# A change to a kernel

A Trainium2 kernel in raw Bass. Each change is traced through the code before it is run; then its result is given, and at the end why.

## The inputs

From the reference program:

~~~python
kernel_name = 'mk_seq_preln_d1_jaxref_r8_30cbd6'
_drawn_inputs = setup_inputs
def setup_inputs(seed: int=0):
    np.random.seed(seed)
    _w = jnp.asarray
    def _L0_attn_setup():
        import jax, jax.numpy as jnp
        import numpy as np
        DIM = 128
        B, N = (8, 512)
        EPS = 1e-06
        key = jax.random.key(seed)
        k1, k2, k3, k4 = jax.random.split(key, 4)
        x = jax.random.normal(k1, (B, N, DIM), dtype=jnp.float32)
        s = 1.0 / np.sqrt(DIM)
        W_qkv = jax.random.uniform(k2, (3 * DIM, DIM), jnp.float32, -s, s)
        W_out = jax.random.uniform(k3, (DIM, DIM), jnp.float32, -s, s)
        b_out = jax.random.uniform(k4, (DIM,), jnp.float32, -s, s)
        return {'x': x, 'W_qkv': W_qkv, 'W_out': W_out, 'b_out': b_out}
    _L0_attn_in = _L0_attn_setup()
    def _L0_ffn_setup():
        import math
        import jax, jax.numpy as jnp
        from jax import lax
        import numpy as np
        E = 16
        K = 2
        CF = 1.25
        key = jax.random.key(seed)
        k0, k1, k2, k3, k4 = jax.random.split(key, 5)
        B, S, D, H = (2, 256, 128, 128)
        scale = 0.02
        return {'x': jax.random.normal(k0, (B, S, D), dtype=jnp.float32), 'router_w': jax.random.normal(k1, (D, E), dtype=jnp.float32) * scale, 'gate_w': jax.random.normal(k2, (E, D, H), dtype=jnp.float32) * scale, 'up_w': jax.random.normal(k3, (E, D, H), dtype=jnp.float32) * scale, 'down_w': jax.random.normal(k4, (E, H, D), dtype=jnp.float32) * scale}
    _L0_ffn_in = _L0_ffn_setup()
    _d = {'L0_attn_x': _L0_attn_in['x'], 'L0_attn_W_qkv': _L0_attn_in['W_qkv'], 'L0_attn_W_out': _L0_attn_in['W_out'], 'L0_attn_b_out': _L0_attn_in['b_out'], 'L0_ffn_router_w': _L0_ffn_in['router_w'], 'L0_ffn_gate_w': _L0_ffn_in['gate_w'], 'L0_ffn_up_w': _L0_ffn_in['up_w'], 'L0_ffn_down_w': _L0_ffn_in['down_w']}
    _x0 = _d['L0_attn_x']
    _d['L0_attn_x'] = jax.random.normal(jax.random.fold_in(jax.random.key(seed), 1), (16, 256, 128), dtype=_x0.dtype)
    del _x0
    return _d
def setup_inputs(seed=0):
    import zlib
    import numpy as np
    out = dict(_drawn_inputs(seed))
    spreads = {}
    factors = {'L0_ffn_router_w': 8.0, 'L0_ffn_gate_w': 8.0, 'L0_ffn_up_w': 8.0, 'L0_ffn_down_w': 8.0}
    for name, (base, spread) in spreads.items():
        noise = np.random.default_rng([zlib.crc32(name.encode()), seed]).standard_normal(out[name].shape)
        drawn = base * np.exp(spread * noise) if base else spread * noise
        out[name] = jnp.asarray(drawn.astype(out[name].dtype))
    for name, factor in factors.items():
        out[name] = (out[name] * factor).astype(out[name].dtype)
    return out
~~~

## The kernel

This version passes the check below. Parts that the changes do not touch are left out, as marked.

~~~python
import concourse.bass as bass
from concourse import mybir
from concourse.alu_op_type import AluOpType as ALU
from contextlib import ExitStack
def linear_attention_moe(nc, x, w_qkv, w_out, b_out, router_w, gate_w, up_w, down_w,
                         xbuf, y2, out):
    F32, BF16 = mybir.dt.float32, mybir.dt.bfloat16
    I32, U32 = mybir.dt.int32, mybir.dt.uint32
    ACT = mybir.ActivationFunctionType
    AX = mybir.AxisListType.X
    P = 128
    NB, N, D = x.shape
    TB = N // P
    NT = NB * TB
    E = router_w.shape[1]
    K = 2
    CAP = -(-NB * N * K * 5 // (E * 4))
    BLK = 256
    A = BLK // P
    MAXB = -(-K * CAP // BLK)
    PITCH = MAXB * BLK + BLK
    SPARE = E * PITCH
    U = 4
    MINTURNS = 3
    SPARES = MINTURNS * U - CAP * K // BLK
    DROPPED = SPARE + SPARES * BLK
    MAXN = K * NB * N // BLK + E
    MAXN += -MAXN % U
    NTOK = NB * N
    W = D + 4
    FIRST, TOKEN = D, D + 1
    R = 4
    FIRSTS = (0, 1, 4, 8, 12, 16)
    MAGIC = float(0x5f3759df)
    ATT_EPS, LN_EPS = 1e-6, 1e-5
    with ExitStack() as ctx:
        def sb(name, shape, dt=F32):
            return ctx.enter_context(nc.sbuf_tensor(name, shape, dt))
        def sem(name):
            return ctx.enter_context(nc.semaphore(name))
        banks = [ctx.enter_context(nc.psum_tensor(f"bank{i}", [P, 512], F32)) for i in range(8)]
# ... lines 42 to 56 left out
        before = sb("before", [P, P], BF16)
# ... lines 58 to 76 left out
        wts = sb("wts", [P, NT, K])
        st1 = sb("st1", [P, NT, 6])
        st2 = sb("st2", [P, R, TB, 6])
        mv1 = sb("mv1", [P, NT, 2])
        rs1 = sb("rs1", [P, NT])
        nb1 = sb("nb1", [P, NT])
        nw1 = sb("nw1", [P, 3, NT])
        nw1_i = sb("nw1_i", [P, NT], I32)
        mv2 = sb("mv2", [P, R, TB, 2])
        rs2 = sb("rs2", [P, R * TB])
        nb2 = sb("nb2", [P, R * TB])
        nw2 = sb("nw2", [P, 3, R * TB])
        nw2_i = sb("nw2_i", [P, R * TB], I32)
        xn = sb("xn", [P, R, TB, D])
        xnT = sb("xnT", [P, R, N])
        qk = sb("qk", [P, R, 2 * N])
        gs = sb("gs", [P, R, 2 * D + 1])
        den = sb("den", [P, R, TB])
        zz = sb("zz", [P, R, TB])
        xf = sb("xf", [P, R, TB, W])
        xfT = sb("xfT", [P, R, N])
        lmax = sb("lmax", [P, R, TB])
        lsub = sb("lsub", [P, R, TB, E])
        ex = sb("ex", [P, R, TB, E])
# ... lines 101 to 134 left out
        second = sb("second", [P, U, A])
        dst = sb("dst", [P, U, A], U32)
        G = 4
# ... lines 138 to 143 left out
        d_spare = sem("d_spare")
        c_tail = sem("c_tail")
        c_pool = sem("c_pool")
        c_dve = sem("c_dve")
        c_w = sem("c_w")
        c_wc = sem("c_wc")
        names = ("st1 ag1 nb1 newton nb2 xn T cT QK qr qk G gT M ms O den zz xb x1 st2 ag2 xf T2 cT2 R lmax lsub ex "
                 "mx ix esum rec wraw oh s1 s2 rank rsel p1 pos psel red kept slotk slots tags").split()
        S = {n: sem("a_" + n) for n in names}
        d_sc = [sem(f"d_sc{i}") for i in range(R)]
        t_names = "cnt_ps cnt cnt2 tail more nblk cum skip done blocks eblk skipped skips tables"
        T = {n: sem("t_" + n) for n in t_names.split()}
        d_tail = sem("d_tail")
# ... lines 157 to 159 left out
        B = {n: sem("b_" + n) for n in b_names}
# ... lines 161 to 163 left out
        d_out = sem("d_out")
        def need(eng, s, n):
            if not (isinstance(n, int) and n <= 0):
                eng.wait_ge(s, n)
# ... lines 168 to 171 left out
        XQ = NT // 4
        def run(steps, order):
            for s in steps:
                for stage, lag in order:
                    if 0 <= s - lag < NB:
                        stage(s - lag)
        STEPS = range(-3, NB + 5)
        def write_tails(eng, half):
            eng.wait_ge(T["tail"], 1)
            for e in range(half, E, 2):
                r = eng.value_load(tail_i[0:1, e:e + 1], min_val=e * PITCH, max_val=e * PITCH + K * CAP)
                eng.dma_start(xbuf[bass.ds(r, BLK), :].rearrange("(p a) w -> p a w", a=A),
                              tailrows[:, :, :]).then_inc(d_tail, 16)
        @block.sync
        def _(sp):
            sp.dma_start(xs[:, 0:XQ, :], x_t[:, 0:XQ, :]).then_inc(d_x[0], 16)
            sp.dma_start(wqkv_sb[:, :, :], w_qkv.rearrange("(c p) d -> p c d", p=P)).then_inc(d_w, 16)
            sp.dma_start(wout_sb[:, :], w_out).then_inc(d_w, 16)
            sp.dma_start(rw_sb[:, :], router_w).then_inc(d_w, 16)
            sp.dma_start(brow[0:1, :], b_out.rearrange("(a d) -> a d", a=1)).then_inc(d_w, 16)
            for i in range(1, 4):
                sp.dma_start(xs[:, i * XQ:(i + 1) * XQ, :], x_t[:, i * XQ:(i + 1) * XQ, :]).then_inc(d_x[i], 16)
            sp.dma_start(gu_sb[:, 0:E, 0:D], gate_w.rearrange("e d h -> d e h")).then_inc(d_gu, 16)
            sp.dma_start(gu_sb[:, 0:E, D:2 * D], up_w.rearrange("e d h -> d e h")).then_inc(d_gu, 16)
            sp.dma_start(dn_sb[:, 0:E, :], down_w.rearrange("e h d -> h e d")).then_inc(d_dn, 16)
            sp.wait_ge(c_pool, 2)
            sp.wait_ge(c_tail, 2)
            for i in range(SPARES):
                sp.dma_start(xbuf[SPARE + i * BLK:SPARE + (i + 1) * BLK, :].rearrange("(p a) w -> p a w", a=A),
                             tailrows[:, :, :]).then_inc(d_spare, 16)
            sp.dma_start(y2.rearrange("(p r) d -> p r d", p=P),
                         zeros[:, :].unsqueeze(1).to_broadcast([P, K * NTOK // P, D])).then_inc(d_zero, 16)
            write_tails(sp, 0)
            sp.wait_ge(T["tables"], 1)
            turns = sp.value_load(turns_i[0:1, 0:1], min_val=0, max_val=MAXN // U - MINTURNS) + MINTURNS
            sp.wait_ge(d_spare, 16 * SPARES)
            sp.wait_ge(d_tail, 16 * E)
            for i in range(4):
                sp.wait_ge(d_sc[i], 4 * NT * K)
            def load(b, u, again):
                if again:
                    sp.wait_ge(B["xeT_ps"], b - U + 1)
                    sp.wait_ge(B["dst"], b - U + 1)
                    r = sp.value_load(row_i[0:1, bass.ds(b, 1)], min_val=0, max_val=DROPPED - BLK)
                else:
                    r = sp.value_load(row_i[0:1, b:b + 1], min_val=0, max_val=DROPPED - BLK)
                sp.dma_start(xe[:, u, :, :].rearrange("p a w -> p (a w)"),
                             xbuf[bass.ds(r, BLK), :].rearrange("(p a) w -> p (a w)", a=A)).then_inc(d_xe[u], 16)
            for u in range(U):
                load(u, u, False)
            with sp.Fori(1, turns) as i:
                for u in range(U):
                    load(U * i + u, u, True)
            sp.wait_ge(y_all, 1)
            for g in range(NT // G):
                sp.dma_start(yg[:, 0, G * g:G * g + G, :], y2_t[:, G * g:G * g + G, :]).then_inc(d_yg[g], 16)
            for g in range(NT // G):
                sp.wait_ge(f_out, G * (g + 1))
                sp.dma_start(out_t[:, G * g:G * g + G, :], xa[:, G * g:G * g + G, :]).then_inc(d_out, 16)
            sp.wait_ge(d_out, 16 * (NT // G))
        @block.gpsimd
        def _(pool):
            nc.gpsimd.memset(zeros[:, :], 0.0).then_inc(c_pool, 1)
            nc.gpsimd.memset(tailrows[:, :, :], 0.0).then_inc(c_pool, 1)
            nc.gpsimd.memset(ident[:, :], 0.0).then_inc(c_pool, 1)
            nc.gpsimd.memset(tri_f[:, :], 1.0).then_inc(c_pool, 1)
            nc.gpsimd.iota(iota_i[:, 0, :], pattern=[[1, E]], base=0, channel_multiplier=0).then_inc(c_pool, 1)
            nc.gpsimd.iota(iota_i[:, 1, :], pattern=[[PITCH, E]], base=0, channel_multiplier=0).then_inc(c_pool, 1)
            nc.gpsimd.iota(tok_i[:, :], pattern=[[P, NT]], base=0, channel_multiplier=1).then_inc(c_pool, 1)
            nc.gpsimd.iota(blk_i[:, :], pattern=[[1, MAXN]], base=0, channel_multiplier=0).then_inc(c_pool, 1)
            nc.gpsimd.iota(steps_i[:, :], pattern=[[BLK, MAXB]], base=0, channel_multiplier=0).then_inc(c_pool, 1)
            pool.wait_ge(c_pool, 9)
            nc.gpsimd.memset(tailrows[:, :, FIRST:FIRST + 1], -1.0).then_inc(c_tail, 1)
            nc.gpsimd.memset(tailrows[:, :, TOKEN:TOKEN + 1], float(K * NTOK)).then_inc(c_tail, 1)
            nc.gpsimd.affine_select(out=ident[:, :], in_=ident[:, :], compare_op=ALU.not_equal, fill=1.0,
                                    base=0, pattern=[[-1, P]], channel_multiplier=1).then_inc(c_pool, 1)
            nc.gpsimd.affine_select(out=tri_f[:, :], in_=tri_f[:, :], compare_op=ALU.is_gt, fill=0.0,
                                    base=0, pattern=[[1, P]], channel_multiplier=-1).then_inc(c_pool, 1)
            def scatter_rows(c):
                def stage(g):
                    if c == 0:
                        pool.wait_ge(S["slots"], g + 1)
                        pool.wait_ge(S["tags"], g + 1)
                    j = c // K
                    col = (TB * g + j) * K + c % K
                    nc.gpsimd.indirect_dma_start(
                        out=xbuf, out_offset=bass.IndirectOffsetOnAxis(ap=slots[:, col:col + 1], axis=0),
                        in_=xf[:, g % R, j, :], in_offset=None,
                        bounds_check=SPARE - 1, oob_is_err=False).then_inc(d_sc[g % R], 16)
                return stage
            run(STEPS, [(scatter_rows(c), 3) for c in range(TB * K)])
            pool.wait_ge(T["tables"], 1)
            turns = pool.value_load(turns_i[0:1, 0:1], min_val=0, max_val=MAXN // U - MINTURNS) + MINTURNS
            pool.wait_ge(d_zero, 16)
            def scatter(b, u):
                pool.wait_ge(B["dst"], b + 1)
                pool.sem_inc(B["seen_ye"], 1)
                pool.wait_ge(B["ye"], b + 1)
                pool.sem_inc(B["seen_ye"], 1)
                for a in range(A):
                    nc.gpsimd.indirect_dma_start(
                        out=y2, out_offset=bass.IndirectOffsetOnAxis(ap=dst[:, u, a:a + 1], axis=0),
                        in_=ye[:, u, a, :], in_offset=None,
                        bounds_check=K * NTOK - 1, oob_is_err=False).then_inc(d_ye[u], 16)
            with pool.Fori(0, turns) as i:
                for u in range(U):
                    scatter(U * i + u, u)
            for u in range(U):
                pool.wait_ge(d_ye[u], 16 * A * turns)
                pool.sem_inc(B["seen_ye"], 1)
            pool.sem_inc(y_all, 1)
        @block.scalar
        def _(act):
# ... lines 285 to 291 left out
            def cast(name, src, g, out, psum):
                act.wait_ge(S[src], g + 1)
                nc.scalar.activation(out, psum, ACT.Copy).then_inc(S[name], 1)
            def xn_of(q):
                act.wait_ge(S["nb1"], next(c for c in range(1, len(FIRSTS)) if q < FIRSTS[c]))
                for j in range(TB):
                    t = TB * q + j
                    ins = nc.scalar.activation(xn[:, q % R, j, :], xs[:, t, :], ACT.Identity,
                                               bias=nb1[:, t:t + 1], scale=rs1[:, t:t + 1])
                ins.then_inc(S["xn"], 1)
            def xnT_copy(q):
                cast("cT", "T", q, xnT[:, q % R, :], banks[0][:, 0:N])
            def relu(q):
                act.wait_ge(S["QK"], q + 1)
                nc.scalar.activation(qk[:, q % R, :], banks[1][:, :], ACT.Relu).then_inc(S["qr"], 1)
            def relu_eps(q):
                act.wait_ge(S["qr"], q + 1)
                nc.scalar.activation(qk[:, q % R, :], qk[:, q % R, :], ACT.Identity, bias=eps_col[:, :]).then_inc(S["qk"], 1)
            def g_copy(q):
                cast("gT", "G", q, gs[:, q % R, 0:D + 1], banks[2][:, 0:D + 1])
            def m_copy(q):
                cast("ms", "M", q, gs[:, q % R, D + 1:], banks[3][:, 0:D])
            def xf_of(g):
                act.wait_ge(S["nb2"], g + 1)
                if g >= R:
                    act.wait_ge(d_sc[g % R], 16 * TB * K * (g // R))
                for j in range(TB):
                    r = g % R * TB + j
                    ins = nc.scalar.activation(xf[:, g % R, j, 0:D], xa[:, TB * g + j, :], ACT.Identity,
                                               bias=nb2[:, r:r + 1], scale=rs2[:, r:r + 1])
                ins.then_inc(S["xf"], 1)
            def xfT_copy(g):
                cast("cT2", "T2", g, xfT[:, g % R, :], banks[5][:, 0:N])
            def exponent(g):
                act.wait_ge(S["lsub"], g + 1)
                nc.scalar.activation(ex[:, g % R, :, :], lsub[:, g % R, :, :], ACT.Exp).then_inc(S["ex"], 1)
            def tags(g):
                act.wait_ge(S["ix"], g + 1)
                nc.scalar.activation(xf[:, g % R, :, FIRST], tix[:, g % R, :, 0], ACT.Copy)
                nc.scalar.activation(xf[:, g % R, :, TOKEN], tok_f[:, TB * g:TB * g + TB], ACT.Copy).then_inc(S["tags"], 1)
            act.wait_ge(c_dve, 16)
            run(STEPS, [(xfT_copy, 3), (g_copy, 1), (relu, 0), (m_copy, 1), (exponent, 3), (relu_eps, 0), (xnT_copy, -1),
                        (tags, 3), (xf_of, 2), (xn_of, -3)])
            write_tails(act, 1)
            act.wait_ge(T["tables"], 1)
            turns = act.value_load(turns_i[0:1, 0:1], min_val=0, max_val=MAXN // U - MINTURNS) + MINTURNS
            def xeT_copy(b, u):
                act.wait_ge(B["xeT_ps"], b + 1)
                nc.scalar.activation(xeT[:, u % 2, :], banks[u % 2][:, 0:A * P], ACT.Copy).then_inc(B["xeT"], 1)
            def silu(b, u):
                act.wait_ge(B["gu_ps"], b + 1)
                nc.scalar.activation(sg[:, u % 2, :], banks[2 + u % 2][:, 0:A * P], ACT.Silu).then_inc(B["sg"], 1)
            def y_copy(b, u, turn):
                act.wait_ge(B["y_ps"], b + 1)
                if turn is not None:
                    act.wait_ge(d_ye[u], 16 * A * turn)
                nc.scalar.activation(ye[:, u, :, :], banks[4 + u % 2][:, 0:A * D].rearrange("p (a d) -> p a d", a=A),
                                     ACT.Copy).then_inc(B["ye"], 1)
# ... lines 350 to 357 left out
            y_copy(1, 1, None)
            def turn(i, first):
                for u in range(U):
                    xeT_copy(U * i + u, u)
                    silu(U * i + u - 1, (u - 1) % U)
                    y_copy(U * i + u - 2, (u - 2) % U, i if u >= 2 else None if first else i - 1)
# ... lines 364 to 368 left out
            y_copy(U * turns - 1, U - 1, turns - 1)
            act.wait_ge(y_all, 1)
            for g in range(NT // G):
                act.dma_start(yg[:, 1, G * g:G * g + G, :], y2_t[:, NT + G * g:NT + G * g + G, :]).then_inc(d_yg[g], 16)
        @block.vector
        def _(dve):
            dve.wait_ge(c_pool, 11)
            nc.vector.tensor_copy(before[:, :], tri_f[:, :]).then_inc(c_dve, 1)
            nc.vector.memset(ones_bf[:, :], 1.0).then_inc(c_dve, 1)
            nc.vector.memset(ones_row[:, :], 1.0).then_inc(c_dve, 1)
            nc.vector.memset(ones_col[:, :], 1.0).then_inc(c_dve, 1)
            nc.vector.memset(eps_col[:, :], ATT_EPS).then_inc(c_dve, 1)
            nc.vector.tensor_copy(iota_e[:, :], iota_i[:, 0, :]).then_inc(c_dve, 1)
            nc.vector.tensor_copy(base_e[:, :], iota_i[:, 1, :]).then_inc(c_dve, 1)
            nc.vector.tensor_copy(tok_f[:, :], tok_i[:, :]).then_inc(c_dve, 1)
            nc.vector.tensor_copy(blk_f[:, :], blk_i[:, :]).then_inc(c_dve, 1)
            nc.vector.tensor_scalar(blkrow_f[:, :], blk_i[:, :], float(BLK), None, ALU.mult).then_inc(c_dve, 1)
            nc.vector.memset(xf[:, :, :, W - 2:W], 0.0).then_inc(c_dve, 1)
            nc.vector.tensor_copy(steps_f[:, :], steps_i[:, :]).then_inc(c_dve, 1)
            nc.vector.memset(seen[:, 0, 0, :, :], 0.0).then_inc(c_dve, 1)
            nc.vector.memset(gu_sb[:, E, :], 0.0).then_inc(c_dve, 1)
            nc.vector.memset(dn_sb[:, E, :], 0.0).then_inc(c_dve, 1)
            nc.vector.memset(onesE[:, :], 1.0).then_inc(c_dve, 1)
            dve.wait_ge(c_dve, 16)
            dve.wait_ge(c_wc, 1)
            newtons = 0
            def newton(mv, nw, nw_i, rs, c):
                ve, a, b, y = nw[:, 0, c], nw[:, 1, c], nw[:, 2, c], rs[:, c]
                ops = [lambda: nc.vector.tensor_scalar(ve, mv, LN_EPS, None, ALU.add),
                       lambda: nc.vector.tensor_scalar(nw_i[:, c], ve.bitcast(I32), 1, None, ALU.logical_shift_right),
                       lambda: nc.vector.tensor_scalar(y.bitcast(I32), nw_i[:, c], -1.0, MAGIC, ALU.mult, ALU.add)]
                for _ in range(3):
                    ops += [lambda: nc.vector.tensor_tensor(a, y, y, ALU.mult),
                            lambda: nc.vector.scalar_tensor_tensor(out=b, in0=a, scalar=-0.5, in1=ve, op0=ALU.mult, op1=ALU.mult),
                            lambda: nc.vector.scalar_tensor_tensor(out=y, in0=b, scalar=1.5, in1=y, op0=ALU.add, op1=ALU.mult)]
                return ops
            after = {}
            def newton_step(chain, op):
                nonlocal newtons
                need(dve, S["newton"], after.get(chain, 0))
                op().then_inc(S["newton"], 1)
                newtons += 1
                after[chain] = newtons
            def first_layernorm(c):
                t0, t1 = TB * FIRSTS[c], TB * FIRSTS[c + 1]
                for i in range(4):
                    if t0 <= i * XQ < t1 or i == t0 // XQ:
                        dve.wait_ge(d_x[i], 16)
                for t in range(t0, t1):
                    ins = nc.vector.bn_stats(st1[:, t, :], xs[:, t, :])
                ins.then_inc(S["st1"], 1)
                dve.wait_ge(S["st1"], c + 1)
                for t in range(t0, t1):
                    ins = nc.vector.bn_aggr(mv1[:, t, :], st1[:, t, :])
                ins.then_inc(S["ag1"], 1)
                dve.wait_ge(S["ag1"], c + 1)
                for op in newton(mv1[:, t0:t1, 1], nw1, nw1_i, rs1, slice(t0, t1)):
                    newton_step(("first", c), op)
                dve.wait_ge(S["newton"], newtons)
                nc.vector.scalar_tensor_tensor(out=nb1[:, t0:t1], in0=mv1[:, t0:t1, 0], scalar=-1.0, in1=rs1[:, t0:t1],
                                               op0=ALU.mult, op1=ALU.mult).then_inc(S["nb1"], 1)
            def second_deviation(k):
                def stage(g):
                    if k == 0:
                        dve.wait_ge(S["ag2"], g + 1)
                    r = g % R
                    newton_step(("second", g), newton(mv2[:, r, :, 1], nw2, nw2_i, rs2, slice(r * TB, r * TB + TB))[k])
                return stage
            def nb_of(g):
                r = g % R
                dve.wait_ge(S["newton"], after["second", g])
                nc.vector.scalar_tensor_tensor(out=nb2[:, r * TB:r * TB + TB], in0=mv2[:, r, :, 0], scalar=-1.0,
                                               in1=rs2[:, r * TB:r * TB + TB], op0=ALU.mult, op1=ALU.mult).then_inc(S["nb2"], 1)
            def add_bias(c):
                dve.wait_ge(d_x[c], 16)
                nc.vector.tensor_tensor(xa[:, c * XQ:(c + 1) * XQ, :], xs[:, c * XQ:(c + 1) * XQ, :],
                                        bias_bc[:, :].unsqueeze(1).to_broadcast([P, XQ, D]), ALU.add).then_inc(S["xb"], 1)
            def attention_sums(q):
                return banks[4][:, 0:TB * (D + 1)].rearrange("p (t d) -> p t d", t=TB)
            def den_of(q):
                dve.wait_ge(S["O"], q + 1)
                nc.vector.tensor_scalar(den[:, q % R, :], attention_sums(q)[:, :, 0], ATT_EPS, None, ALU.add).then_inc(S["den"], 1)
            def zz_of(q):
                dve.wait_ge(S["den"], q + 1)
                nc.vector.reciprocal(zz[:, q % R, :], den[:, q % R, :]).then_inc(S["zz"], 1)
            def x1_of(q):
                dve.wait_ge(S["zz"], q + 1)
                if q % (NB // 4) == 0:
                    dve.wait_ge(S["xb"], q // (NB // 4) + 1)
                for j in range(TB):
                    t = TB * q + j
                    ins = nc.vector.scalar_tensor_tensor(out=xa[:, t, :], in0=attention_sums(q)[:, j, 1:], scalar=zz[:, q % R, j:j + 1],
                                                         in1=xa[:, t, :], op0=ALU.mult, op1=ALU.add)
                ins.then_inc(S["x1"], 1)
            def st2_of(q):
                dve.wait_ge(S["x1"], q + 1)
                for j in range(TB):
                    ins = nc.vector.bn_stats(st2[:, q % R, j, :], xa[:, TB * q + j, :])
                ins.then_inc(S["st2"], 1)
            def ag2_of(q):
                dve.wait_ge(S["st2"], q + 1)
                for j in range(TB):
                    ins = nc.vector.bn_aggr(mv2[:, q % R, j, :], st2[:, q % R, j, :])
                ins.then_inc(S["ag2"], 1)
            def logits():
                return banks[6][:, 0:TB * E].rearrange("p (t e) -> p t e", t=TB)
            def lmax_of(g):
                dve.wait_ge(S["R"], g + 1)
                nc.vector.reduce_max(lmax[:, g % R, :], logits(), AX).then_inc(S["lmax"], 1)
            def lsub_of(g):
                dve.wait_ge(S["lmax"], g + 1)
                nc.vector.tensor_tensor(lsub[:, g % R, :, :], logits(), lmax[:, g % R, :].unsqueeze(2).to_broadcast([P, TB, E]),
                                        ALU.subtract).then_inc(S["lsub"], 1)
            def top_of(g):
                dve.wait_ge(S["ex"], g + 1)
                for j in range(TB):
                    ins = nc.vector.max(top[:, g % R, j, :], ex[:, g % R, j, :])
                ins.then_inc(S["mx"], 1)
            def index_of(g):
                dve.wait_ge(S["mx"], g + 1)
                for j in range(TB):
                    ins = nc.vector.max_index(tix[:, g % R, j, :], top[:, g % R, j, :], ex[:, g % R, j, :])
                ins.then_inc(S["ix"], 1)
            def esum_of(g):
                nc.vector.reduce_sum(esum[:, g % R, :], ex[:, g % R, :, :], AX).then_inc(S["esum"], 1)
            def rsum_of(g):
                dve.wait_ge(S["esum"], g + 1)
                nc.vector.reciprocal(rsum[:, g % R, :], esum[:, g % R, :]).then_inc(S["rec"], 1)
            def wraw_of(g):
                dve.wait_ge(S["rec"], g + 1)
                nc.vector.tensor_tensor(wraw[:, g % R, :, :], top[:, g % R, :, 0:K],
                                        rsum[:, g % R, :].unsqueeze(2).to_broadcast([P, TB, K]), ALU.mult).then_inc(S["wraw"], 1)
            def onehot_of(g):
                dve.wait_ge(S["ix"], g + 1)
                nc.vector.tensor_tensor(oh[:, TB * g:TB * g + TB, :, :],
                                        iota_e[:, :].unsqueeze(1).unsqueeze(1).to_broadcast([P, TB, K, E]),
                                        tix[:, g % R, :, 0:K].unsqueeze(3).to_broadcast([P, TB, K, E]),
                                        ALU.is_equal).then_inc(S["oh"], 1)
            def seen_first(g):
                dve.wait_ge(S["oh"], g + 1)
                need(dve, S["s2"], g)
                nc.vector.tensor_tensor(seen[:, g % R, 1, :, :], seen[:, g % R, 0, :, :], oh[:, TB * g, :, :],
                                        ALU.add).then_inc(S["s1"], 1)
            def seen_second(g):
                dve.wait_ge(S["s1"], g + 1)
                nc.vector.tensor_tensor(seen[:, (g + 1) % R, 0, :, :], seen[:, g % R, 1, :, :], oh[:, TB * g + 1, :, :],
                                        ALU.add).then_inc(S["s2"], 1)
            def place(g):
                dve.wait_ge(S["rank"], g + 1)
                rk = banks[7][:, 0:TB * K * E].rearrange("p (t k e) -> p t k e", t=TB, k=K)
                nc.vector.tensor_tensor(sel[:, g % R, 0, :, :, :], rk, oh[:, TB * g:TB * g + TB, :, :], ALU.mult).then_inc(S["rsel"], 1)
                nc.vector.scalar_tensor_tensor(out=p1[:, g % R, :, :], in0=rk[:, :, 1, :], scalar=float(CAP),
                                               in1=base_e[:, :].unsqueeze(1).to_broadcast([P, TB, E]),
                                               op0=ALU.min, op1=ALU.add).then_inc(S["p1"], 1)
                dve.wait_ge(S["p1"], g + 1)
                nc.vector.scalar_tensor_tensor(out=pos[:, g % R, :, :], in0=rk[:, :, 0, :], scalar=float(CAP),
                                               in1=p1[:, g % R, :, :], op0=ALU.min, op1=ALU.add).then_inc(S["pos"], 1)
            def psel_of(g):
                dve.wait_ge(S["pos"], g + 1)
                nc.vector.tensor_tensor(sel[:, g % R, 1, :, :, :], pos[:, g % R, :, :].unsqueeze(2).to_broadcast([P, TB, K, E]),
                                        oh[:, TB * g:TB * g + TB, :, :], ALU.mult).then_inc(S["psel"], 1)
            def red_of(g):
                dve.wait_ge(S["rsel"], g + 1)
                dve.wait_ge(S["psel"], g + 1)
                nc.vector.reduce_sum(rank_slot[:, g % R, :, :, :], sel[:, g % R, :, :, :, :], AX).then_inc(S["red"], 1)
            def kept_of(g):
                dve.wait_ge(S["red"], g + 1)
                nc.vector.tensor_scalar(kept[:, TB * g:TB * g + TB, :], rank_slot[:, g % R, 0, :, :], float(CAP), None,
                                        ALU.is_lt).then_inc(S["kept"], 1)
            def slotk_of(g):
                dve.wait_ge(S["kept"], g + 1)
                nc.vector.scalar_tensor_tensor(out=slotk[:, g % R, :, :], in0=rank_slot[:, g % R, 1, :, :], scalar=float(-DROPPED),
                                               in1=kept[:, TB * g:TB * g + TB, :], op0=ALU.add, op1=ALU.mult).then_inc(S["slotk"], 1)
            def slots_of(g):
                dve.wait_ge(S["slotk"], g + 1)
                nc.vector.tensor_scalar(slots[:, TB * K * g:TB * K * (g + 1)],
                                        slotk[:, g % R, :, :].rearrange("p t k -> p (t k)"), float(DROPPED), None,
                                        ALU.add).then_inc(S["slots"], 1)
            def wts_of(g):
                dve.wait_ge(S["wraw"], g + 1)
                nc.vector.tensor_tensor(wts[:, TB * g:TB * g + TB, :], wraw[:, g % R, :, :], kept[:, TB * g:TB * g + TB, :], ALU.mult)
            first_layernorm(0)
            first_layernorm(1)
            n = [second_deviation(k) for k in range(12)]
            order = [(n[3], 2), (seen_second, 4), (n[4], 2), (lmax_of, 3), (n[5], 2), (lsub_of, 3), (n[6], 2), (esum_of, 4),
                     (n[7], 2), (rsum_of, 4), (n[8], 2), (wraw_of, 4), (top_of, 3), (n[9], 2), (wts_of, 4), (index_of, 3),
                     (n[10], 2), (onehot_of, 3), (n[11], 2), (seen_first, 3), (nb_of, 2), (den_of, 1), (zz_of, 1),
                     (x1_of, 1), (place, 3), (st2_of, 1), (psel_of, 3), (ag2_of, 1), (red_of, 3), (kept_of, 3),
                     (slotk_of, 3), (n[0], 1), (slots_of, 3), (n[1], 1), (n[2], 1)]
            early = {-2: (0, None), -1: (1, 2), 0: (None, 3), 1: (2, None), 2: (3, 4)}
            for s in STEPS:
                bias, firsts = early.get(s, (None, None))
                if bias is not None:
                    add_bias(bias)
                if firsts is not None:
                    first_layernorm(firsts)
                run([s], order)
            dve.wait_ge(T["cnt_ps"], 1)
            nc.vector.tensor_scalar(cnt[:, :], banks[7][:, 0:E], float(CAP), None, ALU.min).then_inc(T["cnt"], 1)
            dve.wait_ge(T["cnt"], 1)
            nc.vector.scalar_tensor_tensor(out=cnt2[:, :], in0=banks[7][:, E:2 * E], scalar=float(CAP), in1=cnt[:, :],
                                           op0=ALU.min, op1=ALU.add).then_inc(T["cnt2"], 1)
            dve.wait_ge(T["cnt2"], 1)
            nc.vector.tensor_tensor(tail_i[:, :], cnt2[:, :], base_e[:, :], ALU.add).then_inc(T["tail"], 1)
            nc.vector.tensor_tensor(more[:, :, :], cnt2[:, :].unsqueeze(2).to_broadcast([P, E, MAXB]),
                                    steps_f[:, :].unsqueeze(1).to_broadcast([P, E, MAXB]), ALU.is_gt).then_inc(T["more"], 1)
            dve.wait_ge(T["more"], 1)
            nc.vector.reduce_sum(nblk[:, :], more[:, :, :], AX).then_inc(T["nblk"], 1)
            dve.wait_ge(T["nblk"], 1)
            nc.vector.tensor_tensor_scan(cum[:, :], onesE[:, :], nblk[:, :], 0.0, ALU.mult, ALU.add).then_inc(T["cum"], 1)
            dve.wait_ge(T["cum"], 1)
            nc.vector.tensor_tensor(done[:, :, :], cum[:, :].unsqueeze(1).to_broadcast([P, MAXN, E]),
                                    blk_f[:, :].unsqueeze(2).to_broadcast([P, MAXN, E]), ALU.is_le).then_inc(T["done"], 1)
            nc.vector.tensor_scalar(skip[:, :], nblk[:, :], float(-BLK), float(PITCH), ALU.mult, ALU.add).then_inc(T["skip"], 1)
            nc.vector.tensor_scalar(blocks[:, :], cum[:, E - 1:E], float(MINTURNS * U), None, ALU.max).then_inc(T["blocks"], 1)
            dve.wait_ge(T["done"], 1)
            nc.vector.reduce_sum(eblk[:, :], done[:, :, :], AX).then_inc(T["eblk"], 1)
# ... lines 586 to 588 left out
            nc.vector.tensor_tensor(skipped[:, :, :], done[:, :, :], skip[:, :].unsqueeze(1).to_broadcast([P, MAXN, E]),
                                    ALU.mult).then_inc(T["skipped"], 1)
            dve.wait_ge(T["skipped"], 1)
            nc.vector.reduce_sum(skips[:, :], skipped[:, :, :], AX).then_inc(T["skips"], 1)
# ... lines 593 to 598 left out
            def weights(b, u, again):
                e = dve.value_load(exp_i[0:1, bass.ds(b, 1)] if again else exp_i[0:1, b:b + 1], min_val=0, max_val=E)
                if again or u >= 2:
                    dve.wait_ge(B["gu_ps"], b - 1)
                    if again:
                        dve.sem_inc(B["seen_gu"], 1)
                nc.vector.tensor_copy(guw[:, u % 2, :], gu_sb[:, bass.ds(e, 1), :].rearrange("p o h -> p (o h)")).then_inc(B["guw"], 1)
# ... lines 606 to 617 left out
            def hidden(b, u):
                dve.wait_ge(B["sg"], b + 1)
                nc.vector.tensor_tensor(hT[:, u % 2, :], sg[:, u % 2, :], banks[2 + u % 2][:, A * P:2 * A * P],
                                        ALU.mult).then_inc(B["hT"], 1)
            dve.wait_ge(d_gu, 32)
            for u in range(U):
# ... lines 624 to 633 left out
            def first_choice(j):
                if j % G == 0:
                    dve.wait_ge(d_yg[j // G], 16 * K)
                nc.vector.scalar_tensor_tensor(out=ysum[:, j % 4, :], in0=yg[:, 0, j, :], scalar=wts[:, j, 0:1],
                                               in1=xa[:, j, :], op0=ALU.mult, op1=ALU.add).then_inc(f_sum, 1)
            def second_choice(j):
                dve.wait_ge(f_sum, j + 1)
                nc.vector.scalar_tensor_tensor(out=xa[:, j, :], in0=yg[:, 1, j, :], scalar=wts[:, j, 1:2],
                                               in1=ysum[:, j % 4, :], op0=ALU.mult, op1=ALU.add).then_inc(f_out, 1)
            for j in range(0, NT, 2):
                first_choice(j)
                first_choice(j + 1)
                second_choice(j)
                second_choice(j + 1)
        @block.tensor
        def _(pe):
            mm = nc.tensor.matmul
            pe.wait_ge(c_pool, 10)
            pe.wait_ge(c_dve, 3)
            pe.wait_ge(d_w, 64)
            nc.tensor.transpose(banks[0][:, 0:D], wqkv_sb[:, 0, :], ident[:, :])
            nc.tensor.transpose(banks[0][:, D:2 * D], wqkv_sb[:, 1, :], ident[:, :])
            nc.tensor.transpose(banks[0][:, 2 * D:3 * D], wout_sb[:, :], ident[:, :])
            mm(banks[0][:, 3 * D:4 * D], ones_row[:, :], brow[:, :], start=True, stop=True).then_inc(c_w, 1)
# ... lines 658 to 660 left out
            pe.wait_ge(c_wc, 2)
            def rank_of(g):
                pe.wait_ge(S["s1"], g + 1)
                need(pe, S["rsel"], g)
                need(pe, S["pos"], g)
                r = banks[7][:, 0:TB * K * E]
                mm(r, before[:, :], oh[:, TB * g:TB * g + TB, :, :].rearrange("p t k e -> p (t k e)"), start=True, stop=False)
                mm(r, ones_bf[:, :], seen[:, g % R, :, :, :].rearrange("p t k e -> p (t k e)"), start=False, stop=True).then_inc(S["rank"], 1)
            def transposes(bank, src, name):
                for j in range(TB):
                    ins = nc.tensor.transpose(banks[bank][:, j * P:(j + 1) * P], src(j), ident[:, :])
                ins.then_inc(S[name], 1)
            def xn_transposed(q):
                pe.wait_ge(S["xn"], q + 1)
                need(pe, S["cT"], q)
                transposes(0, lambda j: xn[:, q % R, j, :], "T")
            def qk_of(q):
                pe.wait_ge(S["cT"], q + 1)
                need(pe, S["qr"], q)
                for j in range(TB):
                    mm(banks[1][:, N + j * D:N + (j + 1) * D], xnT[:, q % R, j * P:(j + 1) * P], wkT[:, :], start=True, stop=True)
                mm(banks[1][:, 0:N], wqT[:, :], xnT[:, q % R, :], start=True, stop=True).then_inc(S["QK"], 1)
            def g_of(q):
                pe.wait_ge(S["qk"], q + 1)
                need(pe, S["gT"], q)
                k = qk[:, q % R, N:].rearrange("p (t d) -> p t d", t=TB)
# ... lines 687 to 690 left out
                ins.then_inc(S["G"], 1)
            def m_of(q):
                pe.wait_ge(S["gT"], q + 1)
                need(pe, S["ms"], q)
                mm(banks[3][:, 0:D], gs[:, q % R, 0:D], wvo[:, :], start=True, stop=True).then_inc(S["M"], 1)
            def o_of(q):
                pe.wait_ge(S["ms"], q + 1)
                need(pe, S["x1"], q)
                for j in range(TB):
                    ins = mm(banks[4][:, j * (D + 1):(j + 1) * (D + 1)], qk[:, q % R, j * P:(j + 1) * P], gs[:, q % R, D:],
                             start=True, stop=True)
                ins.then_inc(S["O"], 1)
            def xf_transposed(g):
                pe.wait_ge(S["xf"], g + 1)
                need(pe, S["cT2"], g)
                transposes(5, lambda j: xf[:, g % R, j, 0:D], "T2")
            def logits_of(g):
                pe.wait_ge(S["cT2"], g + 1)
                need(pe, S["lsub"], g)
                for j in range(TB):
                    ins = mm(banks[6][:, j * E:(j + 1) * E], xfT[:, g % R, j * P:(j + 1) * P], rw_sb[:, :], start=True, stop=True)
                ins.then_inc(S["R"], 1)
            run(STEPS, [(logits_of, 3), (m_of, 1), (o_of, 1), (rank_of, 3), (g_of, 0), (xf_transposed, 2), (qk_of, -1),
                        (xn_transposed, -2)])
            pe.wait_ge(S["slots"], NB)
            pe.wait_ge(S["s2"], NB)
            mm(banks[7][:, 0:K * E], ones_bf[:, :], seen[:, NB % R, 0, :, :].rearrange("p k e -> p (k e)"),
               start=True, stop=True).then_inc(T["cnt_ps"], 1)
            pe.wait_ge(T["tables"], 1)
            pe.wait_ge(d_dn, 16)
            turns = pe.value_load(turns_i[0:1, 0:1], min_val=0, max_val=MAXN // U - MINTURNS) + MINTURNS
            def transpose_in(b, u, turn):
                pe.wait_ge(d_xe[u], 16 * turn)
                if b is not None:
                    pe.wait_ge(B["xeT"], b - 1)
                for a in range(A):
                    ins = nc.tensor.transpose(banks[u % 2][:, a * P:(a + 1) * P], xe[:, u, a, 0:D], ident[:, :])
                ins.then_inc(B["xeT_ps"], 1)
# ... lines 729 to 764 left out
_INS = ['L0_attn_x', 'L0_attn_W_qkv', 'L0_attn_W_out', 'L0_attn_b_out', 'L0_ffn_router_w',
        'L0_ffn_gate_w', 'L0_ffn_up_w', 'L0_ffn_down_w']
def kernel(**inputs):
# ... lines 768 to 773 left out
    for name in _INS:
        a = _np.ascontiguousarray(inputs[name])
        arrays[f"in_{name}_dram"] = a
        args.append(nc.dram_tensor(f"in_{name}_dram", a.shape, _mybir.dt.from_np(a.dtype), kind="ExternalInput").ap())
    f32 = _mybir.dt.float32
    D = inputs['L0_attn_x'].shape[-1]
    E, CAPK, BLK = inputs['L0_ffn_router_w'].shape[1], 1280, 256
    T = inputs['L0_attn_x'].shape[0] * inputs['L0_attn_x'].shape[1]
    rows = E * (CAPK + BLK) + 7 * BLK
    xbuf = nc.dram_tensor("expert_rows", (rows, D + 4), f32).ap()
    y2 = nc.dram_tensor("expert_results", (2 * T, D), f32).ap()
    out = nc.dram_tensor("out_0_dram", tuple(inputs['L0_attn_x'].shape), f32, kind="ExternalOutput").ap()
# ... lines 786 to 789 left out
~~~

## The check

Each version is built for the chip and then run in the instruction-level simulator with its race detector on. The run must end, and the outputs must be finite and agree with the reference within bounds. A version can fail by a data race, a semaphore race, a deadlock, NaN or inf, wrong values, a read of memory that it has not written, or a refusal by the build. The simulator fills memory that was never written with NaN and refuses most reads of bytes that still belong to an earlier tile.

## Change 1, to the kernel above

~~~diff
--- before.py
+++ after.py
@@ -29,9 +29,8 @@
     NTOK = NB * N
     W = D + 4
     FIRST, TOKEN = D, D + 1
-    R = 4
+    R = 6
     FIRSTS = (0, 1, 4, 8, 12, 16)
-    MAGIC = float(0x5f3759df)
     ATT_EPS, LN_EPS = 1e-6, 1e-5
     with ExitStack() as ctx:
         def sb(name, shape, dt=F32):
@@ -80,13 +79,12 @@
         mv1 = sb("mv1", [P, NT, 2])
         rs1 = sb("rs1", [P, NT])
         nb1 = sb("nb1", [P, NT])
-        nw1 = sb("nw1", [P, 3, NT])
-        nw1_i = sb("nw1_i", [P, NT], I32)
+        ve1 = sb("ve1", [P, NT])
         mv2 = sb("mv2", [P, R, TB, 2])
         rs2 = sb("rs2", [P, R * TB])
         nb2 = sb("nb2", [P, R * TB])
-        nw2 = sb("nw2", [P, 3, R * TB])
-        nw2_i = sb("nw2_i", [P, R * TB], I32)
+        ve2 = sb("ve2", [P, R * TB])
+        minus_half = sb("minus_half", [P, NT])
         xn = sb("xn", [P, R, TB, D])
         xnT = sb("xnT", [P, R, N])
         qk = sb("qk", [P, R, 2 * N])
@@ -147,7 +145,7 @@
         c_dve = sem("c_dve")
         c_w = sem("c_w")
         c_wc = sem("c_wc")
-        names = ("st1 ag1 nb1 newton nb2 xn T cT QK qr qk G gT M ms O den zz xb x1 st2 ag2 xf T2 cT2 R lmax lsub ex "
+        names = ("st1 ag1 nb1 ve1 rs1 ve2 rs2 nb2 xn T cT QK qr qk G gT M ms O den zz xb x1 st2 ag2 xf T2 cT2 R lmax lsub ex "
                  "mx ix esum rec wraw oh s1 s2 rank rsel p1 pos psel red kept slotk slots tags").split()
         S = {n: sem("a_" + n) for n in names}
         d_sc = [sem(f"d_sc{i}") for i in range(R)]
@@ -175,7 +173,9 @@
                 for stage, lag in order:
                     if 0 <= s - lag < NB:
                         stage(s - lag)
-        STEPS = range(-3, NB + 5)
+        STEPS = range(-1, NB + 6)
+        EARLY_FIRSTS = {-1: (0, 1), 1: (2,), 2: (3,), 4: (4,)}
+        EARLY_BIAS = {0: (0,), 2: (1,), 3: (2,), 4: (3,)}
         def write_tails(eng, half):
             eng.wait_ge(T["tail"], 1)
             for e in range(half, E, 2):
@@ -206,8 +206,8 @@
             turns = sp.value_load(turns_i[0:1, 0:1], min_val=0, max_val=MAXN // U - MINTURNS) + MINTURNS
             sp.wait_ge(d_spare, 16 * SPARES)
             sp.wait_ge(d_tail, 16 * E)
-            for i in range(4):
-                sp.wait_ge(d_sc[i], 4 * NT * K)
+            for i in range(R):
+                sp.wait_ge(d_sc[i], 16 * TB * K * len(range(i, NB, R)))
             def load(b, u, again):
                 if again:
                     sp.wait_ge(B["xeT_ps"], b - U + 1)
@@ -235,18 +235,31 @@
             nc.gpsimd.memset(tailrows[:, :, :], 0.0).then_inc(c_pool, 1)
             nc.gpsimd.memset(ident[:, :], 0.0).then_inc(c_pool, 1)
             nc.gpsimd.memset(tri_f[:, :], 1.0).then_inc(c_pool, 1)
+            nc.gpsimd.memset(minus_half[:, :], -0.5).then_inc(c_pool, 1)
             nc.gpsimd.iota(iota_i[:, 0, :], pattern=[[1, E]], base=0, channel_multiplier=0).then_inc(c_pool, 1)
             nc.gpsimd.iota(iota_i[:, 1, :], pattern=[[PITCH, E]], base=0, channel_multiplier=0).then_inc(c_pool, 1)
             nc.gpsimd.iota(tok_i[:, :], pattern=[[P, NT]], base=0, channel_multiplier=1).then_inc(c_pool, 1)
             nc.gpsimd.iota(blk_i[:, :], pattern=[[1, MAXN]], base=0, channel_multiplier=0).then_inc(c_pool, 1)
             nc.gpsimd.iota(steps_i[:, :], pattern=[[BLK, MAXB]], base=0, channel_multiplier=0).then_inc(c_pool, 1)
-            pool.wait_ge(c_pool, 9)
+            pool.wait_ge(c_pool, 10)
             nc.gpsimd.memset(tailrows[:, :, FIRST:FIRST + 1], -1.0).then_inc(c_tail, 1)
             nc.gpsimd.memset(tailrows[:, :, TOKEN:TOKEN + 1], float(K * NTOK)).then_inc(c_tail, 1)
             nc.gpsimd.affine_select(out=ident[:, :], in_=ident[:, :], compare_op=ALU.not_equal, fill=1.0,
                                     base=0, pattern=[[-1, P]], channel_multiplier=1).then_inc(c_pool, 1)
             nc.gpsimd.affine_select(out=tri_f[:, :], in_=tri_f[:, :], compare_op=ALU.is_gt, fill=0.0,
                                     base=0, pattern=[[1, P]], channel_multiplier=-1).then_inc(c_pool, 1)
+            def deviations(mv, ve, rs, names, count, c):
+                nc.gpsimd.tensor_scalar(ve[:, c], mv, LN_EPS, None, ALU.add).then_inc(S[names[0]], 1)
+                pool.wait_ge(S[names[0]], count)
+                nc.gpsimd.tensor_tensor(rs[:, c], ve[:, c], minus_half[:, c], ALU.pow).then_inc(S[names[1]], 1)
+            def first_deviations(c):
+                t0, t1 = TB * FIRSTS[c], TB * FIRSTS[c + 1]
+                pool.wait_ge(S["ag1"], c + 1)
+                deviations(mv1[:, t0:t1, 1], ve1, rs1, ("ve1", "rs1"), c + 1, slice(t0, t1))
+            def deviations_of(g):
+                pool.wait_ge(S["ag2"], g + 1)
+                r = g % R
+                deviations(mv2[:, r, :, 1], ve2, rs2, ("ve2", "rs2"), g + 1, slice(r * TB, r * TB + TB))
             def scatter_rows(c):
                 def stage(g):
                     if c == 0:
@@ -259,7 +272,10 @@
                         in_=xf[:, g % R, j, :], in_offset=None,
                         bounds_check=SPARE - 1, oob_is_err=False).then_inc(d_sc[g % R], 16)
                 return stage
-            run(STEPS, [(scatter_rows(c), 3) for c in range(TB * K)])
+            for s in STEPS:
+                for c in EARLY_FIRSTS.get(s, ()):
+                    first_deviations(c)
+                run([s], [(deviations_of, 3)] + [(scatter_rows(c), 5) for c in range(TB * K)])
             pool.wait_ge(T["tables"], 1)
             turns = pool.value_load(turns_i[0:1, 0:1], min_val=0, max_val=MAXN // U - MINTURNS) + MINTURNS
             pool.wait_ge(d_zero, 16)
@@ -330,8 +346,8 @@
                 nc.scalar.activation(xf[:, g % R, :, FIRST], tix[:, g % R, :, 0], ACT.Copy)
                 nc.scalar.activation(xf[:, g % R, :, TOKEN], tok_f[:, TB * g:TB * g + TB], ACT.Copy).then_inc(S["tags"], 1)
             act.wait_ge(c_dve, 16)
-            run(STEPS, [(xfT_copy, 3), (g_copy, 1), (relu, 0), (m_copy, 1), (exponent, 3), (relu_eps, 0), (xnT_copy, -1),
-                        (tags, 3), (xf_of, 2), (xn_of, -3)])
+            run(STEPS, [(xn_of, -1), (relu, 1), (m_copy, 2), (relu_eps, 1), (exponent, 4), (xnT_copy, 0), (xf_of, 3), (g_copy, 1),
+                        (xfT_copy, 3), (tags, 4)])
             write_tails(act, 1)
             act.wait_ge(T["tables"], 1)
             turns = act.value_load(turns_i[0:1, 0:1], min_val=0, max_val=MAXN // U - MINTURNS) + MINTURNS
@@ -372,7 +388,7 @@
                 act.dma_start(yg[:, 1, G * g:G * g + G, :], y2_t[:, NT + G * g:NT + G * g + G, :]).then_inc(d_yg[g], 16)
         @block.vector
         def _(dve):
-            dve.wait_ge(c_pool, 11)
+            dve.wait_ge(c_pool, 12)
             nc.vector.tensor_copy(before[:, :], tri_f[:, :]).then_inc(c_dve, 1)
             nc.vector.memset(ones_bf[:, :], 1.0).then_inc(c_dve, 1)
             nc.vector.memset(ones_row[:, :], 1.0).then_inc(c_dve, 1)
@@ -391,25 +407,7 @@
             nc.vector.memset(onesE[:, :], 1.0).then_inc(c_dve, 1)
             dve.wait_ge(c_dve, 16)
             dve.wait_ge(c_wc, 1)
-            newtons = 0
-            def newton(mv, nw, nw_i, rs, c):
-                ve, a, b, y = nw[:, 0, c], nw[:, 1, c], nw[:, 2, c], rs[:, c]
-                ops = [lambda: nc.vector.tensor_scalar(ve, mv, LN_EPS, None, ALU.add),
-                       lambda: nc.vector.tensor_scalar(nw_i[:, c], ve.bitcast(I32), 1, None, ALU.logical_shift_right),
-                       lambda: nc.vector.tensor_scalar(y.bitcast(I32), nw_i[:, c], -1.0, MAGIC, ALU.mult, ALU.add)]
-                for _ in range(3):
-                    ops += [lambda: nc.vector.tensor_tensor(a, y, y, ALU.mult),
-                            lambda: nc.vector.scalar_tensor_tensor(out=b, in0=a, scalar=-0.5, in1=ve, op0=ALU.mult, op1=ALU.mult),
-                            lambda: nc.vector.scalar_tensor_tensor(out=y, in0=b, scalar=1.5, in1=y, op0=ALU.add, op1=ALU.mult)]
-                return ops
-            after = {}
-            def newton_step(chain, op):
-                nonlocal newtons
-                need(dve, S["newton"], after.get(chain, 0))
-                op().then_inc(S["newton"], 1)
-                newtons += 1
-                after[chain] = newtons
-            def first_layernorm(c):
+            def first_moments(c):
                 t0, t1 = TB * FIRSTS[c], TB * FIRSTS[c + 1]
                 for i in range(4):
                     if t0 <= i * XQ < t1 or i == t0 // XQ:
@@ -421,22 +419,14 @@
                 for t in range(t0, t1):
                     ins = nc.vector.bn_aggr(mv1[:, t, :], st1[:, t, :])
                 ins.then_inc(S["ag1"], 1)
-                dve.wait_ge(S["ag1"], c + 1)
-                for op in newton(mv1[:, t0:t1, 1], nw1, nw1_i, rs1, slice(t0, t1)):
-                    newton_step(("first", c), op)
-                dve.wait_ge(S["newton"], newtons)
+            def first_offsets(c):
+                t0, t1 = TB * FIRSTS[c], TB * FIRSTS[c + 1]
+                dve.wait_ge(S["rs1"], c + 1)
                 nc.vector.scalar_tensor_tensor(out=nb1[:, t0:t1], in0=mv1[:, t0:t1, 0], scalar=-1.0, in1=rs1[:, t0:t1],
                                                op0=ALU.mult, op1=ALU.mult).then_inc(S["nb1"], 1)
-            def second_deviation(k):
-                def stage(g):
-                    if k == 0:
-                        dve.wait_ge(S["ag2"], g + 1)
-                    r = g % R
-                    newton_step(("second", g), newton(mv2[:, r, :, 1], nw2, nw2_i, rs2, slice(r * TB, r * TB + TB))[k])
-                return stage
             def nb_of(g):
                 r = g % R
-                dve.wait_ge(S["newton"], after["second", g])
+                dve.wait_ge(S["rs2"], g + 1)
                 nc.vector.scalar_tensor_tensor(out=nb2[:, r * TB:r * TB + TB], in0=mv2[:, r, :, 0], scalar=-1.0,
                                                in1=rs2[:, r * TB:r * TB + TB], op0=ALU.mult, op1=ALU.mult).then_inc(S["nb2"], 1)
             def add_bias(c):
@@ -547,22 +537,17 @@
             def wts_of(g):
                 dve.wait_ge(S["wraw"], g + 1)
                 nc.vector.tensor_tensor(wts[:, TB * g:TB * g + TB, :], wraw[:, g % R, :, :], kept[:, TB * g:TB * g + TB, :], ALU.mult)
-            first_layernorm(0)
-            first_layernorm(1)
-            n = [second_deviation(k) for k in range(12)]
-            order = [(n[3], 2), (seen_second, 4), (n[4], 2), (lmax_of, 3), (n[5], 2), (lsub_of, 3), (n[6], 2), (esum_of, 4),
-                     (n[7], 2), (rsum_of, 4), (n[8], 2), (wraw_of, 4), (top_of, 3), (n[9], 2), (wts_of, 4), (index_of, 3),
-                     (n[10], 2), (onehot_of, 3), (n[11], 2), (seen_first, 3), (nb_of, 2), (den_of, 1), (zz_of, 1),
-                     (x1_of, 1), (place, 3), (st2_of, 1), (psel_of, 3), (ag2_of, 1), (red_of, 3), (kept_of, 3),
-                     (slotk_of, 3), (n[0], 1), (slots_of, 3), (n[1], 1), (n[2], 1)]
-            early = {-2: (0, None), -1: (1, 2), 0: (None, 3), 1: (2, None), 2: (3, 4)}
             for s in STEPS:
-                bias, firsts = early.get(s, (None, None))
-                if bias is not None:
-                    add_bias(bias)
-                if firsts is not None:
-                    first_layernorm(firsts)
-                run([s], order)
+                for c in EARLY_BIAS.get(s, ()):
+                    add_bias(c)
+                for c in EARLY_FIRSTS.get(s, ()):
+                    first_moments(c)
+                for c in EARLY_FIRSTS.get(s, ()):
+                    first_offsets(c)
+                run([s], [(ag2_of, 3), (place, 5), (seen_second, 5), (esum_of, 5), (psel_of, 5), (rsum_of, 5), (red_of, 5),
+                          (wraw_of, 5), (kept_of, 5), (slotk_of, 5), (wts_of, 5), (slots_of, 5), (lmax_of, 4),
+                          (nb_of, 3), (lsub_of, 4), (den_of, 2), (top_of, 4), (zz_of, 2), (index_of, 4),
+                          (x1_of, 2), (onehot_of, 4), (seen_first, 4), (st2_of, 2)])
             dve.wait_ge(T["cnt_ps"], 1)
             nc.vector.tensor_scalar(cnt[:, :], banks[7][:, 0:E], float(CAP), None, ALU.min).then_inc(T["cnt"], 1)
             dve.wait_ge(T["cnt"], 1)
@@ -648,7 +633,7 @@
         @block.tensor
         def _(pe):
             mm = nc.tensor.matmul
-            pe.wait_ge(c_pool, 10)
+            pe.wait_ge(c_pool, 11)
             pe.wait_ge(c_dve, 3)
             pe.wait_ge(d_w, 64)
             nc.tensor.transpose(banks[0][:, 0:D], wqkv_sb[:, 0, :], ident[:, :])
@@ -710,8 +695,8 @@
                 for j in range(TB):
                     ins = mm(banks[6][:, j * E:(j + 1) * E], xfT[:, g % R, j * P:(j + 1) * P], rw_sb[:, :], start=True, stop=True)
                 ins.then_inc(S["R"], 1)
-            run(STEPS, [(logits_of, 3), (m_of, 1), (o_of, 1), (rank_of, 3), (g_of, 0), (xf_transposed, 2), (qk_of, -1),
-                        (xn_transposed, -2)])
+            run(STEPS, [(rank_of, 5), (qk_of, 1), (m_of, 2), (logits_of, 4), (xn_transposed, 0), (o_of, 2), (g_of, 1),
+                        (xf_transposed, 3)])
             pe.wait_ge(S["slots"], NB)
             pe.wait_ge(S["s2"], NB)
             mm(banks[7][:, 0:K * E], ones_bf[:, :], seen[:, NB % R, 0, :, :].rearrange("p k e -> p (k e)"),
~~~

### Trace

1. The hunks, in order.
   - `R` goes from 4 to 6 and `MAGIC` goes.
   - `nw1`, `nw1_i`, `nw2`, `nw2_i` become `ve1`, `ve2`, `minus_half`.
   - Semaphore `newton` becomes `ve1 rs1 ve2 rs2`; `d_sc` has 6 entries.
   - `STEPS` is -1..21, with tables `EARLY_FIRSTS` and `EARLY_BIAS`.
   - sync waits on 6 `d_sc` counts.
   - Pool gains one memset, deviation code, and scatter lag 5; `c_pool` thresholds are 10, 12 and 11.
   - ACT, DVE and PE orders and lags change. DVE loses Newton, and layernorm splits into `first_moments` and `first_offsets`.

2. Sizes: x is (16, 256, 128), so NB=16, TB=2, NT=32, XQ=8, K=2, E=16. Per unit of R, `xn` is 1024 B, `xnT` 1024, `qk` 2048, `gs` 1028, `xf` 1056 and `xfT` 1024, plus about 1 KiB of small tiles. Two more units add roughly 16 KiB. The large visible users (`xs` and `xa` at 16 KiB each, `yg` 32 KiB, `gu_sb` at most 17 KiB, `dn_sb` at most 8.5 KiB) leave ample room under 208 KiB, though some declarations are left out. There are five more semaphores.

3. `c_pool`: five memsets and five iotas give 10, and the Pool wait is 10. The two `affine_select` give 11 (`ident`) and 12 (`tri_f`). PE waits 11 and needs `ident`; DVE waits 12 and needs `tri_f`. `sp.wait_ge(c_pool, 2)` still covers `zeros` and `tailrows`, and `minus_half` is written before the wait for 10.

4. Are the Pool operands legal? `mv1[:, t0:t1, 1]`, `ve1`, `rs1` and `minus_half` are SBUF tiles, never PSUM. For the second norm the slice reaches R*TB=12, below the 32 columns of `minus_half`. The Trainium skill does not say whether `ALU.pow` is accepted on this engine; it is a residual risk. The value is (var+eps)^-0.5, the same quantity Newton approximated. `ve` to `rs` has its wait: `pool.wait_ge(S[names[0]], count)`.

5. First layernorm. At s=-1 DVE emits moments 0 and 1, with ag1=1 then 2. Pool emits deviations 0 and 1 and DVE then waits rs1≥1 and ≥2. No DVE offset precedes the moments that Pool needs. `xn_of(0)` at s=-1 wants nb1≥1; q=1 at s=0 wants 2; q=4 at s=3 wants 3 (emitted at s=1); q=8 at s=7 wants 4 (s=2); q=12 at s=11 wants 5 (s=4). ACT reads `rs1` written by Pool: nb1 follows DVE's rs1 wait, so the order is transitive. The bias for q=0,4,8,12 is used at s=2,6,10,14 and emitted at s=0,2,3,4.

6. Does a step deadlock? Take step s.
   - PE: `rank_of(s-5)` needs s1, rsel and pos from step s-1. `qk_of(s-1)` needs cT from s-1. `m_of(s-2)` needs gT from s-1. `logits_of(s-4)` needs cT2 and lsub from s-1. `xn_transposed(s)` needs xn from s-1. Those start freely.
   - ACT: `relu(s-1)` takes QK, `m_copy(s-2)` takes M, then `relu_eps`. `exponent(s-4)` needs DVE's lsub, and `xnT_copy(s)` takes T.
   - PE `o_of` needs ms and `g_of` needs qk, both ahead of `exponent` on ACT.
   - DVE: `ag2_of(s-3)` needs st2 of s-1; `place(s-5)` needs rank, first on PE; lmax needs R. `nb_of(s-3)` needs rs2.

7. Can Pool supply rs2? `deviations_of(s-3)` comes before this step's scatters and needs ag2, first in DVE's `run` list for the step. Pool's earlier scatters (g=s-6) need slots from DVE step s-1 and tags(s-6) from ACT step s-2. So nb2 is reached, then lsub and the exponent; top, `zz`, index, x1, onehot and `seen_first` follow. `seen_first(s-4)` needs s2≥s-4, supplied by `seen_second(s-5)` earlier in the step. PE's last item, `xf_transposed(s-3)`, needs xf; ACT's `g_copy` needs G, issued ahead of that item; `tags(s-4)` needs ix. No cycle.

8. Ends. At s=20, g=15 has lag 5, and s=21 is empty. `seen_second(15)` writes slot 16%6=4 and the count matmul reads `seen[:, NB % R, 0]`, also slot 4.

9. Slot reuse at distance 6, middle trip g=8 over g=2.
   - `rs2`: Pool writes after ag2≥9, at DVE step 11. By then DVE ran `lmax_of(6)` at step 10, whose R implies T2, hence xf(6), so ACT's xf(2) read is finished. `nb2` has the same cover.
   - `mv2`: `ag2_of(8)` follows `nb_of(2)`, which waited rs2≥3, so Pool's read is over.
   - `ve2`: `nb_of(7)` waited rs2≥8 before ag2(8), so Pool's earlier pow operations are complete.
   - `st2`: `st2_of(8)` at step 10 follows the rs2≥3 wait, which implies ag2(2) completed.

10. More slots. `relu(8)` overwrites `qk` slot 2 after QK(8), and PE starts and completes matmuls in program order, so `o_of(2)` is done. `gs` follows G in the same way. `xn` and `xnT` are protected by T then cT, and by QK then qr. `ex` is rewritten after lsub(8), long after DVE's rec waits. `tix` is rewritten after ex(8), which follows ACT's tags(2).

11. `xf` and its DMAs. `xf_of(8)` waits `16 * TB * K * (g // R)` = 64 on `d_sc[2]`; `xf_of(14)` waits 128. Scatter(14) needs tags(14), issued after xf_of(14), so no later DMA can fill that count. `tags(8)` comes after `xf_of(8)` and is covered by its wait. The last scatter(2) is issued at Pool step 7 and ACT wants it at step 11. Final sync counts: three groups for i=0..3 give 192, two for i=4,5 give 128, and `len(range(i, NB, R))` produces these.

12. PSUM. Bank 0 is guarded by cT, bank 1 by qr, 2 by gT, 3 by ms, 4 by x1, 5 by cT2, 6 by lsub, 7 by rsel and pos. Every count is g for the previous group, and each reader precedes the increment waited for. The final bank 7 matmul waits slots≥16, which follows all `place` reads.

13. DVE reorder within lag 5: esum needs ex(g), waited by `top_of(g)` one step earlier. `wts_of` waits wraw and follows `slotk_of`, which waited kept. `red_of` waits rsel and psel. `psel_of` waits pos. `den_of` waits O. No removed Newton wait guarded anything beyond those in steps 4, 5 and 9. The left-out parts of `g_of` and `gate_up` are not judged.

14. Weighing: no ordering or count fault was found. The riskiest new access is Pool's write of `rs2` over a slot ACT read six groups earlier; `lmax_of`'s `dve.wait_ge(S["R"], g + 1)`, ahead of the next `ag2_of`, closes it. The remaining doubt is `ALU.pow` on Pool. A pass is expected.

Verdict before the run: it passes the check (chance of passing: 87 in 100).

### Result

The version passed the check.

## Why change 1 passed

A near version deadlocked:

~~~text
DeadlockException: Deadlock detected!
simulate(): machine quiescent with 27 timeline(s) still parked — deadlock:
  core 0 I-1309: parked on SemWait { wait: SyncWait { sync_type: semaphore, id: 194, ant_name: Some("b_xeT_ps"), wait_mode: sem_ge_imm, wait_value: Some(1), wait_reg: None }, receive_overhead_ns: 8 }
  core 0 I-200: parked on SemWait { wait: SyncWait { sync_type: semaphore, id: 164, ant_name: Some("d_sc0"), wait_mode: sem_ge_imm, wait_value: Some(256), wait_reg: None }, receive_overhead_ns: 0 }
[cut]
~~~

From that version to this one:

~~~diff
--- before.py
+++ after.py
@@ -174,5 +174,5 @@
                     if 0 <= s - lag < NB:
                         stage(s - lag)
-        STEPS = range(-1, NB + 7)
+        STEPS = range(-1, NB + 6)
         EARLY_FIRSTS = {-1: (0, 1), 1: (2,), 2: (3,), 4: (4,)}
         EARLY_BIAS = {0: (0,), 2: (1,), 3: (2,), 4: (3,)}
@@ -207,6 +207,6 @@
             sp.wait_ge(d_spare, 16 * SPARES)
             sp.wait_ge(d_tail, 16 * E)
-            for i in range(4):
-                sp.wait_ge(d_sc[i], 4 * NT * K)
+            for i in range(R):
+                sp.wait_ge(d_sc[i], 16 * TB * K * len(range(i, NB, R)))
             def load(b, u, again):
                 if again:
@@ -276,5 +276,5 @@
                 for c in EARLY_FIRSTS.get(s, ()):
                     first_deviations(c)
-                run([s], [(scatter_rows(0), 6), (deviations_of, 3)] + [(scatter_rows(c), 6) for c in range(1, TB * K)])
+                run([s], [(deviations_of, 3)] + [(scatter_rows(c), 5) for c in range(TB * K)])
             pool.wait_ge(T["tables"], 1)
             turns = pool.value_load(turns_i[0:1, 0:1], min_val=0, max_val=MAXN // U - MINTURNS) + MINTURNS
~~~

With `R = 6`, the 16 groups no longer divide evenly over the scatter semaphores. Slots 0 to 3 serve three groups each, and slots 4 and 5 serve two. A group adds `16 * TB * K` = 64, so the final values are 192 and 128. Sync now waits for exactly these through `16 * TB * K * len(range(i, NB, R))`, over all six semaphores.

The near version kept `4 * NT * K` = 256 in `for i in range(4)`. That was right at `R = 4`, where each semaphore served four groups. At six slots `d_sc0` stops at 192, and I-200 is parked on `d_sc0` with wait value 256. Sync stands before its first `load`, so no `xe` block is requested. PE's `transpose_in` therefore cannot raise `b_xeT_ps`, and I-1309 is parked there at value 1, likely ACT's `xeT_copy`; the message names no engine.

The deciding rule comes from the code: a wait must not exceed the total of the increments. The old loop also left `d_sc[4]` and `d_sc[5]` unwaited; that alone was not run. Slot reuse inside the pipeline holds separately, because `xf_of` waits for `16 * TB * K * (g // R)`.

The trace in hindsight. The forecast was right. Step 11 decided it: three groups give 192, two give 128, and the new wait produces both, which is the very place where the near version hung. The result settles step 4's doubt for the build and simulator only: `ALU.pow` on Pool was accepted there, and a chip was not run. Step 2's room estimate and step 6's ordering around `g_of` rested partly on left-out lines; the pass agrees with both.

To carry over. When the number of rotating slots with one DMA semaphore each changes, recount the groups per slot, uneven remainders included. Compare every final wait and its loop bound with those totals, since a constant such as `4 * NT * K` can hide the old slot count.
